# A change to a kernel

A Trainium2 kernel in raw Bass. Each change is traced through the code before it is run; then its result is given, and at the end why.

## The inputs

From the reference program:

~~~python
kernel_name = 'mk_xattn_ffn_d2_seqx_r4_66c015'
~~~

The reference program's inputs, by name, type and shape:

~~~text
x: float32 [2, 1024, 256]
ctx_768: float32 [2, 77, 192]
mask_BxS_bf1: bool [2, 1024]
mask_BxS2_bf1: bool [2, 77]
L0_xattn_Wq: float32 [256, 256]
L0_xattn_bq: float32 [256]
L0_xattn_Wkv: float32 [512, 192]
L0_xattn_bkv: float32 [512]
L0_xattn_Wo: float32 [256, 256]
L0_xattn_bo: float32 [256]
L0_ffn_Wg: float32 [8, 256]
L0_ffn_W1: float32 [8, 1024, 256]
L0_ffn_b1: float32 [8, 1024]
L0_ffn_Wo: float32 [256, 512]
L0_ffn_bo: float32 [256]
L1_xattn_Wq: float32 [256, 128]
L1_xattn_Wk: float32 [192, 128]
L1_xattn_Wv: float32 [192, 256]
L1_xattn_W_film_in: float32 [256, 512]
L1_xattn_b_film_in: float32 [512]
L1_xattn_W_film_out: float32 [256, 512]
L1_xattn_b_film_out: float32 [512]
L1_xattn_g_norm_in: float32 [256]
L1_xattn_b_norm_in: float32 [256]
L1_xattn_g_norm_out: float32 [256]
L1_xattn_b_norm_out: float32 [256]
L1_xattn_g_ffn: float32 [256]
L1_xattn_b_ffn: float32 [256]
L1_xattn_W1: float32 [256, 1024]
L1_xattn_b1: float32 [1024]
L1_xattn_W2: float32 [1024, 256]
L1_xattn_b2: float32 [256]
L1_xattn_log_dt: float32 [256]
L1_xattn_A_re: float32 [256, 64]
L1_xattn_A_im: float32 [256, 64]
L1_xattn_C_re: float32 [256, 64]
L1_xattn_C_im: float32 [256, 64]
L1_xattn_D_skip: float32 [256]
L1_xattn_mod_gate: float32 []
L1_ffn_w_gate: float32 [256, 8]
L1_ffn_w_expert: float32 [256, 256]
L1_ffn_b_expert: float32 [256]
~~~

## The kernel

This version passes the check below. Parts that the changes do not touch are left out, as marked.

~~~python
import math
from contextlib import ExitStack
import concourse.bass as bass
from concourse import mybir
P = 128
NB, L, D = 2, 1024, 256
NT, TB = NB * L // P, L // P
KD = D // P
BLK = 512
NBLK = NB * L // BLK
S2, DC = 77, 192
CC = DC // 2
# ... lines 13 to 17 left out
NE, HID0 = 8, 512
# ... lines 19 to 24 left out
BIAS_ROW = 96
NSEL = 2
# ... lines 27 to 32 stand in the diff
BROWS = 2 * 32 + NE
HUGE = 1.0e30
TAKEN = -3.0e38
ROUND = 1.5 * 2.0 ** 23
# ... lines 37 to 43 left out
AX = mybir.AxisListType.X
# ... lines 45 to 48 left out
    def done(self, ins):
        self.n += 1
        ins.then_inc(self.sem, 1)
    def settle(self):
        self.eng.wait_ge(self.sem, self.n)
def build(nc, d, out, last="F"):
    ctx = ExitStack()
    with ctx:
# ... lines 57 to 61 left out
        ps = ctx.enter_context(nc.psum_tensor("ps", [P, 8, BLK], F32))
        X = sb("X", [P, NT, D])
# ... lines 64 to 71 left out
        halfpi = sb("halfpi", [P, 1])
# ... lines 73 to 81 left out
        rows = sb("rows", [P, 9, D])
        BO0, BOF, GNI, BNI, GNO, BNO, B2, DSKIP, BEXP = range(9)
# ... lines 84 to 89 left out
        class Region:
            def __init__(self, at=0):
                self.at = at
            def take(self, *dims):
                n = math.prod(dims)
# ... lines 95 to 121 left out
        sig, gt, gT, yb = rb.take(2, HID0), rb.take(2, HID0), rb.take(2, 4, P), rb.take(2, D)
        rt = [rb.take(NT, NE) for _ in range(12)]
        r1 = [rb.take(NT) for _ in range(8)]
        r8 = [rb.take(NE) for _ in range(6)]
        pos = rb.take(NSEL, NT)
# ... lines 127 to 133 stand in the diff
        slotid = sb("slotid", [P, ST])
        teI = sb("teI", [P, ST], I32)
        lowhot, hihot = sb("lowhot", [P, 4, P], BF16), sb("hihot", [P, 4, 2, ST], BF16)
        b1r = sb("b1r", [BROWS, 2 * HID0], BF16)
        picked = sb("picked", [BROWS, ST], BF16)
        erow = sb("erow", [BROWS, 1])
        iota, pcol = sb("iota", [P, P]), sb("pcol", [P, 1])
        rk = Region()
        KS0r, KS0i, KSCr, KSCi = (rk.take(4, D) for _ in range(4))
        KS0n, KSCn = rk.take(D), rk.take(D)
# ... lines 144 to 149 stand in the diff
        rc = Region(keep_k)
        U, XIN = rc.take(NT, D), rc.take(NT, D)
# ... lines 152 to 180 left out
        lg, oh, fs = rf.take(NT, NE), rf.take(NT, NE), rf.take(8, NT, NE)
        r16 = rf.take(6, NT)
# ... lines 183 to 189 stand in the diff
            lnB_stats lnB_rstd zB_ready zTB_ps zTB_sb lgB_ps lgB_exp0 lgB_exp ohB_ready cntB_ps
            hot_ready table_ps route_ready w1all_in b1_zero b1_in b1r_ready z_out
            gx0 gx1 xTg_ps xTg_sb h_ps sig_ready g_ready gT_ps gT_sb yB_ps yB_ready ys0 ys1 gy0 gy1 xB_done
            kp_exp kp_par kv_arg mag_ready k_trig k_sin k_used k_ps k_sb k_out k_in w2_in wfilm_in ks_ps ks_sb ks_done
# ... lines 194 to 201 left out
        def load(eng, dst, src, signal):
            eng.dma_start(dst, src).then_inc(s[signal], 16)
# ... lines 204 to 213 left out
        def ln_stats(v, own, src, n, at, signal, bs=0):
# ... lines 215 to 225 left out
        def normalise(v, dst, src, k):
            return v.tensor_scalar(dst, src, mv[:, k, 0:1], rstd[:, k:k + 1], ALU.subtract, ALU.mult)
        def chan(i, c):
            v = kp[:, i, :].rearrange("p (j c) -> p j c", j=2)[:, :, c * 16:(c + 1) * 16]
            return v.unsqueeze(3).broadcast_to([P, 2, 16, R])
        def bank(i, n=BLK):
# ... lines 232 to 238 stand in the diff
            load(sp, desc8[:], d["c_desc8"].rearrange("p (a b) -> p a b", a=4), "consts_in")
            load(sp, ramps[:], d["c_ramps"].rearrange("p (a b) -> p a b", a=2), "consts_in")
            load(sp, wk0[:], chunked("wk0", 2), "wA_in")
# ... lines 242 to 249 stand in the diff
                load(sp, rows[:, i, :], prow(name), "rows_in")
            load(sp, wg0[:], chunked("wg0", KD), "wB_in")
            load(sp, wof[:], chunked("wof", 4), "wB_in")
            load(sp, erow[:], d["c_erow"], "wB_in")
            load(sp, slotid[:], d["c_slot"], "wB_in")
            for e in range(NE):
                load(sp, w1all[:, :, e, :], d["w1t"][e].rearrange("(k p) n -> p k n", p=P), "w1all_in")
            load(sp, wq1[:], d["wq1"], "wC_in")
            load(sp, wk1[:], chunked("L1_xattn_Wk", 2), "wC_in")
            load(sp, wv1[:], chunked("L1_xattn_Wv", 2), "wC_in")
            load(sp, mgate[:], d["mod_gate"].broadcast_to([P, 1]), "wC_in")
            load(sp, tmask8[:], d["text_mask"], "wC_in")
            load(sp, vmask8[:].rearrange("p b k -> p (b k)"),
                 d["vision_mask"].rearrange("b k -> (b k)").rearrange("(o n) -> o n", o=1).broadcast_to([P, NB * S2]),
                 "wC_in")
# ... lines 265 to 270 stand in the diff
                load(sp, kp[h * NS:(h + 1) * NS, 4, :],
                     d["L1_xattn_log_dt"][h * P:(h + 1) * P].rearrange("(o d) -> o d", o=1).broadcast_to([NS, P]),
# ... lines 273 to 281 stand in the diff
                        .then_inc(s["z_out"], 16)
                sp.wait_ge(s["k_sb"], 2 * KCH)
# ... lines 284 to 288 left out
            if "C" in stages:
                load(sp, wfilm[:, :, 0, :], chunked("L1_xattn_W_film_in", KD), "wfilm_in")
                load(sp, wfilm[:, :, 1, :], chunked("L1_xattn_W_film_out", KD), "wfilm_in")
                sp.wait_ge(s["vw_zero"], 1)
                for b in range(NB):
                    load(sp, VW[BIAS_ROW:BIAS_ROW + 1, b, :, :].rearrange("p a b -> p (a b)"), d["b_film"], "bfilm_in")
                for i in range(2):
                    sp.wait_ge(s[f"ys{i}"], 16 * ((ST + 1 - i) // 2))
                for b in range(NB):
                    for k in range(NSEL):
                        rowsb = scr_y[(k * NT + b * TB) * P:(k * NT + (b + 1) * TB) * P, :]
                        load(sp, yg[b][:, k, :, :], rowsb.rearrange("(t p) n -> p t n", p=P), f"gy{b}")
                load(sp, KL, scr_k.rearrange("(k p) n -> p k n", p=P), "k_in")
                load(sp, DF, d["c_dftf"].rearrange("(k p) n -> p k n", p=P), "dft_in")
                load(sp, w1, chunked("L1_xattn_W1", KD), "w2_in")
                load(sp, w2, chunked("L1_xattn_W2", HID1 // P), "w2_in")
                stage_end("sync", sp)
            if "D" in stages:
                load(sp, DI, d["c_dfti"].rearrange("(k p) n -> p k n", p=P), "dfi_in")
                stage_end("sync", sp)
            if "F" in stages:
                for t in range(NT):
                    sp.wait_ge(s["xF_ready"], t + 1)
                    sp.dma_start(out.rearrange("b (t p) n -> p (b t) n", p=P)[:, t, :], X[:, t, :]).then_inc(s["stored"], 16)
                sp.wait_ge(s["stored"], 16 * NT)
            else:
                if "E" in stages:
                    sp.wait_ge(s["xE_done"], NT)
                sp.dma_start(out.rearrange("b (t p) n -> p (b t) n", p=P), X[:]).then_inc(s["stored"], 16)
                sp.wait_ge(s["stored"], 16)
        @block.tensor
        def _(pe):
            def mm(o, l, r, first, final):
                return pe.matmul(o, l, r, start=first, stop=final)
            pe.wait_ge(s["consts_in"], 16 * 9)
            pe.wait_ge(s["wA_in"], 16 * 6)
# ... lines 325 to 330 left out
            for b in range(NB):
                for g in range(2):
                    for c in range(NCH):
# ... lines 334 to 336 left out
                            pe.wait_ge(s["vwo_sb"], n - 3)
                        mm(ps[0:m, 4 + n % 4, 0:D], vblk[:, g, b, c * P:c * P + m], wo0[:, g, :], True, True)\
# ... lines 339 to 344 stand in the diff
                    if n >= 2:
                        pe.wait_ge(s["zTA_sb"], n - 1)
# ... lines 347 to 361 left out
                for step in range(NU + 3):
# ... lines 363 to 380 left out
                    if 0 <= step - 3 < NU:
# ... lines 382 to 384 left out
                        if g == 0 and T >= 2:
                            pe.wait_ge(s["xA_done"], T - 1)
# ... lines 387 to 392 left out
            if "B" in stages:
                pe.wait_ge(s["wB_in"], 64)
# ... lines 395 to 417 left out
                pe.wait_ge(s["b1r_ready"], 3)
# ... lines 419 to 427 left out
                for st in range(ST + 2):
                    if st < ST:
                        u = st
# ... lines 431 to 434 left out
                        for half in range(2):
                            cols = slice(half * HID0, (half + 1) * HID0)
                            o = bank(2 * (u % 2) + half)
                            mm(o, picked[:, u:u + 1].broadcast_to([BROWS, P]), b1r[:, cols], True, False)
# ... lines 439 to 444 left out
                    if 0 <= st - 1 < ST:
                        u = st - 1
# ... lines 447 to 449 left out
                        for f in range(4):
                            ins = pe.transpose(ps[:, 4, f * P:(f + 1) * P], gt[:, u % 2, f * P:(f + 1) * P], ident[:])
                        ins.then_inc(s["gT_ps"], 1)
                    if 0 <= st - 2 < ST:
                        u = st - 2
                        pe.wait_ge(s["gT_sb"], u + 1)
                        if u:
                            pe.wait_ge(s["yB_ready"], u)
# ... lines 458 to 464 stand in the diff
                            pe.wait_ge(s["k_sb"], 2 * c + h)
                        half_rows = slice(64 * h, 64 * h + 64)
# ... lines 467 to 474 left out
            if "C" in stages:
                pe.wait_ge(s["wC_in"], 16 * 6)
# ... lines 477 to 513 left out
                for step in range(NT + 1):
# ... lines 515 to 518 left out
                    if 1 <= step <= 8:
                        m = step - 1
                        if m == 0:
                            pe.wait_ge(s["k_in"], 16)
                            pe.wait_ge(s["dft_in"], 16)
# ... lines 524 to 566 left out
            if "E" in stages:
                pe.wait_ge(s["wE_in"], 16 * 3)
# ... lines 569 to 631 left out
        def _(a):
# ... lines 633 to 635 left out
            for i in range(4):
                a.wait_ge(s["kv_ps"], i + 1)
                if i == 0:
                    a.wait_ge(s["wA_in"], 16 * 6)
                a.activation(kvT[:, i // 2, i % 2, :], bank(i, NB * S2), ACT.Identity,
                             bias=bias0[:, 1 + i // 2, i % 2:i % 2 + 1]).then_inc(s["kv_sb"], 1)
# ... lines 642 to 647 left out
            for b in range(NB):
# ... lines 649 to 653 left out
                for h in range(2):
                    for g in range(2):
                        n = (b * 2 + h) * 2 + g
                        a.wait_ge(s["qT_ps"], n + 1)
                        a.activation(qT[:, g, h * BLK:(h + 1) * BLK], bank(6 + n % 2), ACT.Identity,
                                     bias=bias0[:, 0, g:g + 1]).then_inc(s["qT_sb"], 1)
                NU = 2 * TB
                for step in range(NU + 2):
                    if step < NU:
                        u = b * NU + step
                        a.wait_ge(s["scores_read"], u + 1)
                        a.activation(Pb[:, u % 4, :], Pb[:, u % 4, :], ACT.Exp, scale=1.0 / math.sqrt(DH0))\
# ... lines 666 to 675 left out
            if "B" in stages:
                for n in range(NT):
# ... lines 678 to 680 left out
                    copy(zTB[:, n % 2, :, :], ps[:, n % 2, 0:D].rearrange("p (k c) -> p k c", k=KD)).then_inc(s["zTB_sb"], 1)
# ... lines 682 to 694 stand in the diff
                    a.wait_ge(s["xTg_ps"], u + 1)
                    if u >= 2:
# ... lines 697 to 702 stand in the diff
                        u = st
# ... lines 704 to 706 left out
                        a.activation(sig[:, u % 2, :], bank(2 * (u % 2) + 1), ACT.Sigmoid).then_inc(s["sig_ready"], 1)
                        if u + 1 < ST:
                            put_x(u + 1)
                    if 0 <= st - 1 < ST:
                        u = st - 1
                        a.wait_ge(s["gT_ps"], u + 1)
# ... lines 713 to 731 stand in the diff
                stage_end("scalar", a)
            if "C" in stages:
# ... lines 734 to 749 left out
                for n in range(NT + 1):
                    if n < NT:
# ... lines 752 to 754 left out
                        for h in range(H1):
                            a.activation(Ex[:, n % 2, h * S2:(h + 1) * S2], Sc[:, n % 2, h * S2:(h + 1) * S2], ACT.Exp,
                                         bias=smC[:, n % 2, 3, h:h + 1]).then_inc(s["exC"], 1)
# ... lines 758 to 762 left out
                        for h in range(H1):
                            a.activation(topx[:, n % 2, h, :], top[:, n % 2, h, :], ACT.Exp, bias=smC[:, n % 2, 3, h:h + 1],
# ... lines 765 to 786 left out
            if "E" in stages:
# ... lines 788 to 802 left out
                for i in range(NBLK):
                    for f in range(HID1 // P):
# ... lines 805 to 810 left out
                        a.activation(hT[:, f, :], bank(2 + n % 2), ACT.Gelu, bias=b1p[:, f:f + 1]).then_inc(s["hE_sb"], 1)
# ... lines 812 to 820 left out
        def _(p):
            own = Steps(p, s["own_p"])
            def add_oE(n):
# ... lines 824 to 841 stand in the diff
                    p.tensor_tensor(pv, pv, smA[:, u % 4, :].unsqueeze(2).broadcast_to([P, HG, S2]), ALU.mult)\
                        .then_inc(s["probs_norm"], 1)
            stage_end("gpsimd", p)
            if "B" in stages:
# ... lines 846 to 849 left out
                for st in range(ST + SCAT):
                    if st < ST:
                        if st >= 2:
                            p.wait_ge(s["xTg_ps"], st - 1)
                        p.indirect_dma_start(xg[:, st % 2, :], None, scr_z,
                                             bass.IndirectOffsetOnAxis(ap=idsU[:, st:st + 1], axis=0))\
                            .then_inc(s[f"gx{st % 2}"], 16)
                    if st >= SCAT:
                        u = st - SCAT
# ... lines 859 to 866 stand in the diff
                            p.tensor_tensor(dst.rearrange("p (j c) r -> p j c r", j=2), chan(6, c),
# ... lines 868 to 870 left out
            if "C" in stages:
# ... lines 872 to 880 left out
                for step in range(1, NT + 2):
# ... lines 882 to 891 left out
                    if step <= NT:
# ... lines 893 to 900 left out
                        p.tensor_scalar(xn[:, n % 2, :], U[:, n, :], mv[:, TB + n, 0:1], rstd[:, TB + n:TB + n + 1],
                                        ALU.subtract, ALU.mult).then_inc(s["xn_ready"], 1)
                stage_end("gpsimd", p)
            if "D" in stages:
                for b in range(NB):
# ... lines 906 to 916 left out
                    for t in range(TB):
                        T = b * TB + t
                        p.tensor_tensor(XIN[:, T, :], XIN[:, T, :], rows[:, DSKIP, :], ALU.mult).then_inc(s["xskip"], 1)
                stage_end("gpsimd", p)
            if "E" in stages:
                for T in range(NT):
                    p.tensor_tensor(X[:, T, :], X[:, T, :], rows[:, BNO, :], ALU.add).then_inc(s["xbE"], 1)
# ... lines 924 to 939 left out
        def _(v):
            own = Steps(v, s["own_v"])
            def tt(o, x, y, op):
                own.done(v.tensor_tensor(o, x, y, op))
            def ts(o, x, c1, c2, op0, op1=ALU.bypass):
                own.done(v.tensor_scalar(o, x, c1, c2, op0, op1) if c2 is not None else v.tensor_scalar(o, x, c1, None, op0))
            def stt(o, x, c, y, op0, op1):
                return v.scalar_tensor_tensor(out=o, in0=x, scalar=c, in1=y, op0=op0, op1=op1)
            def bc(x, n):
                return x.unsqueeze(2).broadcast_to([x.shape[0], x.shape[1], n])
            def earlier_tiles(a, b, totals):
# ... lines 951 to 955 left out
                while shift < NT:
                    own.done(v.tensor_copy(b[:, 0:shift, :], a[:, 0:shift, :]))
                    tt(b[:, shift:NT, :], a[:, shift:NT, :], a[:, 0:NT - shift, :], ALU.add)
# ... lines 959 to 964 stand in the diff
                    v.wait_ge(s["kv_sb"], 2 * i + g + 1)
                    for b in range(NB):
# ... lines 967 to 982 stand in the diff
                        v.wait_ge(s["scores_ready"], u + 1)
# ... lines 984 to 987 left out
                        v.tensor_tensor(Pb[:, u % 4, :].rearrange("p (c h k) -> p c h k", c=2, h=4), sv,
                                        mxA[:, u % 4, :].rearrange("p (c h) -> p c h", c=2).unsqueeze(3)
                                        .broadcast_to([P, 2, 4, S2]), ALU.subtract).then_inc(s["scores_read"], 1)
                    if 1 <= step <= NU:
# ... lines 992 to 995 left out
                        v.reciprocal(smA[:, u % 4, :], smA[:, u % 4, :]).then_inc(s["probs_sum"], 1)
                    if step >= 4 and step % 2 == 1:
                        T = b * TB + (step - 5) // 2
                        v.wait_ge(s["oA_ps"], 2 * T + 2)
                        v.wait_ge(s["xbA"], T + 1)
# ... lines 1001 to 1007 stand in the diff
                for i in range(2):
                    v.wait_ge(s["lnB_rstd"], i + 1)
# ... lines 1010 to 1078 stand in the diff
                def red(o, x, kind):
                    own.done(v.tensor_reduce(o, x, AX, kind))
                    own.settle()
                def tts(o, x, y, kind):
                    tt(o, x, y, kind)
                    own.settle()
                def recip(o, x):
                    own.done(v.reciprocal(o, x))
                    own.settle()
                red(r1[0], lgp, ALU.max)
                v.tensor_tensor(rt[0], lgp, bc(r1[0], NE), ALU.subtract).then_inc(s["lgB_exp0"], 1)
# ... lines 1090 to 1093 left out
                for r in range(2):
# ... lines 1095 to 1099 left out
                    if r == 0:
                        own.done(stt(rt[2], rt[4], -2.0, rt[2], ALU.mult, ALU.add))
# ... lines 1102 to 1104 left out
                ts(r1[6], r1[6], 1e-9, None, ALU.add)
                own.settle()
                recip(r1[7], r1[6])
                for k in range(NSEL):
                    tt(cw[:, k, :], r1[3 + k], r1[7], ALU.mult)
# ... lines 1110 to 1114 left out
                tts(rt[10], rt[10], rt[7], ALU.subtract)
                ts(r8[1], r8[0], 1.0 / P, (P - 1.0) / P + FLOOR, ALU.mult, ALU.add)
                own.settle()
                ts(r8[1], r8[1], ROUND, -ROUND, ALU.add, ALU.add)
# ... lines 1119 to 1125 left out
                tts(r8[4], end, r8[1], ALU.subtract)
                ts(r8[4], r8[4], float(P), None, ALU.mult)
# ... lines 1128 to 1132 left out
                ts(phi, pos, 1.0 / P, FLOOR, ALU.mult, ALU.add)
                own.settle()
                ts(phi, phi, ROUND, -ROUND, ALU.add, ALU.add)
                own.settle()
                own.done(stt(plo, phi, -float(P), pos, ALU.mult, ALU.add))
                own.settle()
                for n in range(NSEL * NT):
# ... lines 1140 to 1142 left out
                    ts(lowhot[:, n % 4, :], iota[:], plo[:, k, T:T + 1], None, ALU.is_equal)
                    ts(hihot[:, n % 4, 0, :], iota[:, 0:ST], phi[:, k, T:T + 1], float(k * NT + T + 1), ALU.is_equal, ALU.mult)
# ... lines 1145 to 1148 left out
                ts(te, te, NE - 1.0, None, ALU.min)
                own.settle()
                own.done(v.tensor_copy(teI[:], te))
                ts(picked[:], te[0:BROWS, :], erow[:, 0:1], None, ALU.is_equal)
                v.wait_ge(s["table_ps"], NSEL * NT)
                hi, lo = ps[:, 6, 0:ST], ps[:, 6, ST:2 * ST]
                ts(idw[0], lo, -float(P), None, ALU.add)
                own.settle()
                own.done(stt(idw[1], hi, float(P), idw[0], ALU.mult, ALU.add))
                own.done(stt(idw[2], hi, 0.0, slotid[:], ALU.is_equal, ALU.mult))
                ts(idw[3], hi, NT + 0.5, -float(NT * P), ALU.is_ge, ALU.mult)
                own.settle()
                tt(idw[2], idw[2], idw[1], ALU.add)
                tt(idw[3], idw[3], idw[1], ALU.add)
                own.settle()
                own.done(v.tensor_copy(destU[:], idw[2]))
                ts(idw[3], idw[3], 0.0, None, ALU.max)
# ... lines 1166 to 1168 left out
                def turns4(o, r):
                    ts(r, o, ROUND, -ROUND, ALU.add, ALU.add)
                    own.settle()
                    tt(o, o, r, ALU.subtract)
                    own.settle()
                    return stt(r, o, -1.0, o, ALU.mult, ALU.max)
                def quads(x):
# ... lines 1176 to 1181 stand in the diff
                        v.wait_ge(s["sig_ready"], u + 1)
                        if u >= 2:
                            v.wait_ge(s["gT_ps"], u - 1)
                        v.tensor_tensor(gt[:, u % 2, :], bank(2 * (u % 2)), sig[:, u % 2, :], ALU.mult).then_inc(s["g_ready"], 1)
                    if st >= 2:
                        u = st - 2
                        v.wait_ge(s["yB_ps"], u + 1)
                        if u >= 2:
# ... lines 1190 to 1199 stand in the diff
                    elif part == 4:
                        v.wait_ge(s["k_sin"], 2 * c + 2)
# ... lines 1202 to 1204 left out
                    elif part == 5:
                        tt(quads(tk[0]), quads(flat(Pi)), chan(17, c), ALU.mult)
                        tt(quads(tk[1]), quads(flat(Pr)), chan(17, c), ALU.mult)
                        own.settle()
                    elif part == 6:
                        tt(quads(flat(Pr)), quads(flat(Pr)), chan(16, c), ALU.mult)
                        tt(quads(flat(Pi)), quads(flat(Pi)), chan(16, c), ALU.mult)
                        own.settle()
                    elif part == 7:
                        tt(flat(Pr), flat(Pr), tk[0], ALU.subtract)
                        v.tensor_tensor(flat(Pi), flat(Pi), tk[1], ALU.add).then_inc(s["k_used"], 1)
                    elif part == 8:
                        own.done(stt(flat(Qi), flat(Qr), -1.0, tk[2], ALU.mult, ALU.mult))
# ... lines 1218 to 1220 left out
            if "C" in stages:
                v.wait_ge(s["wC_in"], 16 * 6)
                v.memset(VW[:], 0.0).then_inc(s["vw_zero"], 1)
                for b in range(NB):
                    ts(maskb[:, b, :].rearrange("p (h k) -> p h k", h=H1),
                       vmask8[:, b, :].unsqueeze(1).broadcast_to([P, H1, S2]), HUGE, -HUGE, ALU.mult, ALU.add)
                ts(tmask, tmask8[:], 1.0 / H1, None, ALU.mult)
# ... lines 1228 to 1232 left out
                def add_experts(b):
                    v.wait_ge(s[f"gy{b}"], 32)
                    for t in range(TB):
                        T = b * TB + t
                        own.done(stt(X[:, T, :], yg[b][:, 0, t, :], cw[:, 0, T:T + 1], X[:, T, :], ALU.mult, ALU.add))
                    for t in range(TB):
                        T = b * TB + t
                        v.wait_ge(own.sem, own.n - TB + t + 1)
                        stt(X[:, T, :], yg[b][:, 1, t, :], cw[:, 1, T:T + 1], X[:, T, :], ALU.mult, ALU.add)\
# ... lines 1242 to 1244 left out
                for b in range(NB):
                    for io in range(2):
                        v.wait_ge(s["prepC_ps"], 7 + 2 * b + io + 1)
                        ts(VW[0:S2, b, io, :], ps[0:S2, 2 * b + io, :], mgate[0:S2, 0:1], None, ALU.mult)
                        one = VW[BIAS_ROW:BIAS_ROW + 1, b, io, :]
                        ts(one, one, mgate[BIAS_ROW:BIAS_ROW + 1, 0:1], None, ALU.mult)
                        own.settle()
                        ts(one[:, 0:D], one[:, 0:D], 1.0, None, ALU.add)
                        own.settle()
                        if io == 0:
                            r97 = slice(0, BIAS_ROW + 1)
                            sc, sh = VW[r97, b, 0, 0:D], VW[r97, b, 0, D:2 * D]
                            tt(xn[r97, 0, :], sc, rows[r97, BNI, :], ALU.mult)
                            own.settle()
                            tt(sh, sh, xn[r97, 0, :], ALU.add)
                            tt(sc, sc, rows[r97, GNI, :], ALU.mult)
                            own.settle()
                        v.nop().then_inc(s["prepC_v"], 1)
                def front_u(b):
                    ln_stats(v, own, lambda j: X[:, b * TB + j, :], TB, 0, "lnC_stats")
                    v.wait_ge(s["lnC_rstd"], b + 1)
                    for t in range(TB):
                        normalise(v, U[:, b * TB + t, :], X[:, b * TB + t, :], t).then_inc(s["u_ready"], 1)
# ... lines 1268 to 1274 left out
                for step in range(NT + 1):
# ... lines 1276 to 1279 left out
                    if n < NT:
# ... lines 1281 to 1283 left out
                        stt(S, bank(2 + n % 2, SW), 1.0 / math.sqrt(DH1), maskb[:, n // TB, :], ALU.mult, ALU.add)\
                            .then_inc(s["sC_read"], 1)
                        v.wait_ge(s["sC_read"], n + 1)
                    if n:
                        q_ = smC[:, 1 - par]
                        v.wait_ge(s["ex_sum"], 4 * n)
                        own.done(v.reciprocal(q_[:, 1, :], q_[:, 0, :]))
# ... lines 1291 to 1310 left out
                    if n:
                        E = Ex[:, 1 - par, :]
                        v.wait_ge(s["weighted"], n)
                        stt(E, Rk[:, 1 - par, :], TAKEN / 1.5, E, ALU.is_le, ALU.mult).then_inc(s["attn_ready"], 1)
                    if 1 <= step <= 8:
                        m = step - 1
                        v.wait_ge(s["ks_sb"], m + 1)
                        stt((KSCr, KSCi)[m // 4][:, m % 4, :], (KS0r, KS0i)[m // 4][:, m % 4, :], sgn[:, 0:1],
# ... lines 1319 to 1327 left out
            if "D" in stages:
                for b in range(NB):
                    for m in range(4):
# ... lines 1331 to 1335 left out
                        for r, (kr, ki) in enumerate(((KS0r[:, m, :], KS0i[:, m, :]), (KS0i[:, m, :], k0n),
                                                      (KSCr[:, m, :], KSCi[:, m, :]), (KSCi[:, m, :], kcn))):
                            tt(Y(r), x0r, kr, ALU.mult)
                            tt(T(r), x0i, ki, ALU.mult)
                        own.settle()
                        for r in range(4):
                            tt(Y(r), Y(r), T(r), (ALU.subtract, ALU.add)[r % 2])
                        own.settle()
                        v.wait_ge(s["pr_p"], 4 * (n + 1))
                        tt(Y(2), Y(2), pt_[:, 0, :], ALU.add)
                        tt(Y(3), Y(3), pt_[:, 2, :], ALU.add)
                        own.settle()
                        tt(Y(2), Y(2), pt_[:, 1, :], ALU.subtract)
                        v.tensor_tensor(Y(3), Y(3), pt_[:, 3, :], ALU.add).then_inc(s["yf_ready"], 1)
                    for t in range(TB):
# ... lines 1351 to 1354 left out
                        tt(T, XIN[:, n, :], ps[:, 4 + n % 2, 0:D], ALU.add)
# ... lines 1356 to 1362 left out
            if "E" in stages:
# ... lines 1364 to 1382 left out
                def norm_E(n):
# ... lines 1384 to 1388 left out
                    v.tensor_tensor(oE[:, n % 2, :], oE[:, n % 2, :], rows[:, GNO, :], ALU.mult).then_inc(s["oE_ready"], 1)
                def front_F(i):
# ... lines 1391 to 1395 left out
                    for t in range(4):
                        normalise(v, zF[:, t, :], X[:, 4 * i + t, :], 4 + t).then_inc(s["zF_ready"], 1)
# ... lines 1398 to 1417 left out
            if "F" in stages:
# ... lines 1419 to 1423 left out
                v.tensor_tensor(fs[:, 0], lg, bc(r16[:, 0, :], NE), ALU.subtract).then_inc(s["lgF"], 1)
# ... lines 1425 to 1445 left out
                for T in range(NT):
                    stt(X[:, T, :], yF[:, T, :], r16[:, 5, T:T + 1], X[:, T, :], ALU.mult, ALU.add).then_inc(s["xF_ready"], 1)
# ... lines 1448 to 1510 left out
~~~

## The check

Each version is built for the chip and then run in the instruction-level simulator with its race detector on. The run must end, and the outputs must be finite and agree with the reference within bounds. A version can fail by a data race, a semaphore race, a deadlock, NaN or inf, wrong values, a read of memory that it has not written, or a refusal by the build. The simulator fills memory that was never written with NaN and refuses most reads of bytes that still belong to an earlier tile.

## Change 1, to the kernel above

~~~diff
--- before.py
+++ after.py
@@ -27,6 +27,7 @@
 ST = (NSEL * NB * L + NE * (P - 1)) // P
 FLOOR = -0.5 + 1.0 / 512
 KCH, KPARTS = 4, 9
+KOFF = 2
 KW = 32
 ARENA = 37216
 SCAT = 4
@@ -127,7 +128,6 @@
         phi, plo = rb.take(NSEL, NT), rb.take(NSEL, NT)
         ends8, te = rb.take(ST, NE), rb.take(ST)
         idw = [rb.take(ST) for _ in range(4)]
-        b1s = [x.rearrange("p a b -> p (a b)") for x in (sig, gt)]
         assert rb.at <= ARENA - KD * NE * 2 * HID0
         cw = sb("cw", [P, NSEL, NT])
         idsU, destU = sb("idsU", [P, ST], U32), sb("destU", [P, ST], U32)
@@ -144,6 +144,7 @@
         DF = rk.take(4, L)
         keep_k = rk.at
         kp = sb("kp", [P, 20, P])
+        b1s = [kp[:, 8 * i:8 * i + 8, :].rearrange("p a b -> p (a b)") for i in range(2)]
         tmpD = kp[:].rearrange("p a b -> p (a b)").rearrange("p (a b) -> p a b", b=D)
         rw = Region(ARENA - 3 * 2048)
         wfilm, w1, w2 = rw.take(KD, 2, 2 * D), rw.take(KD, HID1), rw.take(HID1 // P, D)
@@ -183,7 +184,7 @@
         scr_z = nc.dram_tensor("scr_z", [NT * P, D], F32, kind="Internal").ap()
         scr_y = nc.dram_tensor("scr_y", [(NSEL * NT + ST) * P, D], F32, kind="Internal").ap()
         scr_k = nc.dram_tensor("scr_k", [L, D], F32, kind="Internal").ap()
-        names = """x_in consts_in wA_in wB_in wC_in wE_in rows_in kparam_in dft_in
+        names = """x_in0 x_in1 consts_in wA_in wB_in wC_in wE_in rows_in kparam_in dft_in
             own_v own_p own_a stage_end acc_added
             lnA_stats lnA_rstd zA_ready zTA_ps zTA_sb qT_ps qT_sb kv_ps kv_sb kblk_ready vwo_ps vwo_sb
             scores_ready scores_read probs_exp probs_sum probs_norm pt_ps pt_sb oA_ps xA_done xbA
@@ -232,7 +233,6 @@
             return ps[:, i, 0:n]
         @block.sync
         def _(sp):
-            load(sp, X[:], d["x"].rearrange("b (t p) n -> p (b t) n", p=P), "x_in")
             for dst, name in ((ident, "c_ident"), (tri, "c_tri"), (mask16, "c_mask16"), (mask32, "c_mask32"),
                               (sgn, "c_sgn"), (iota, "c_iota"), (pcol, "c_pcol")):
                 load(sp, dst[:], d[name], "consts_in")
@@ -242,8 +242,13 @@
             load(sp, wv0[:], chunked("wv0", 2), "wA_in")
             load(sp, ctxT[:], chunked("ctxT", 2), "wA_in")
             load(sp, bias0[:], d["bias0"].rearrange("p (a k) -> p a k", a=3), "wA_in")
+            load(sp, X[:, 0:TB, :], d["x"].rearrange("b (t p) n -> p (b t) n", p=P)[:, 0:TB, :], "x_in0")
             load(sp, wq0[:], chunked("wq0", KD), "wA_in")
             load(sp, wo0[:], chunked("wo0", KD), "wA_in")
+            load(sp, X[:, TB:NT, :], d["x"].rearrange("b (t p) n -> p (b t) n", p=P)[:, TB:NT, :], "x_in1")
+            sp.wait_ge(s["b1_zero"], 1)
+            for i in range(3):
+                load(sp, b1s[0][32 * i:32 * i + NE, :], d["b1e"], "b1_in")
             for i, name in enumerate(("L0_xattn_bo", "L0_ffn_bo", "L1_xattn_g_norm_in", "L1_xattn_b_norm_in",
                                       "L1_xattn_g_norm_out", "L1_xattn_b_norm_out", "L1_xattn_b2",
                                       "L1_xattn_D_skip", "L1_ffn_b_expert")):
@@ -265,6 +270,7 @@
             load(sp, b1[:], d["b1"], "wE_in")
             load(sp, gb_ffn[:], d["gb_ffn"].rearrange("p (a k) -> p a k", a=2), "wE_in")
             load(sp, wx[:], chunked("wx", KD), "wE_in")
+            sp.wait_ge(s["b1r_ready"], 3)
             for i, name in enumerate(("k_are", "k_aim", "k_cre", "k_cim")):
                 load(sp, kp[:, i, :], d[name], "kparam_in")
             for h in range(2):
@@ -273,9 +279,6 @@
                      "kparam_in")
             stage_end("sync", sp)
             if "B" in stages:
-                sp.wait_ge(s["b1_zero"], 1)
-                for i in range(3):
-                    load(sp, b1s[0][32 * i:32 * i + NE, :], d["b1e"], "b1_in")
                 for i in range(NBLK):
                     sp.wait_ge(s["zB_ready"], 4 * i + 4)
                     sp.dma_start(scr_z.rearrange("(t p) n -> p t n", p=P)[:, 4 * i:4 * i + 4, :], zB[:, 4 * i:4 * i + 4, :])\
@@ -339,6 +342,8 @@
                             .then_inc(s["vwo_ps"], 1)
             pe.wait_ge(s["vwo_sb"], 4 * NCH)
             for b in range(NB):
+                if b:
+                    pe.wait_ge(s["xA_done"], TB)
                 for t in range(TB):
                     n = b * TB + t
                     pe.wait_ge(s["zA_ready"], n + 1)
@@ -458,7 +463,7 @@
                         for f in range(4):
                             ins = mm(ps[:, 5, 0:D], gT[:, u % 2, f, :], wof[:, f, :], f == 0, f == 3)
                         ins.then_inc(s["yB_ps"], 1)
-                    c, h = st // KPARTS - 1, st % KPARTS
+                    c, h = (st - KOFF) // KPARTS - 1, (st - KOFF) % KPARTS
                     if 0 <= c < KCH and h < 2:
                         pe.wait_ge(s["k_used"], 2 * (c + 1))
                         if 2 * c + h:
@@ -682,13 +687,6 @@
                     if n == 4:
                         a.wait_ge(s["kparam_in"], 16 * 6)
                         a.activation(kp[:, 5, :], kp[:, 4, :], ACT.Exp).then_inc(s["kp_exp"], 1)
-                a.wait_ge(s["kp_par"], 1)
-                a.activation(kp[:, 8, :], kp[:, 6, :], ACT.Tanh, scale=0.5).then_inc(s["kp_exp"], 1)
-                a.wait_ge(s["kp_par"], 2)
-                two_pi = 2 * math.pi
-                own.done(a.activation(kp[:, 10, :], kp[:, 7, :], ACT.Sin, scale=two_pi))
-                own.done(a.activation(kp[:, 11, :], kp[:, 9, :], ACT.Sin, scale=-two_pi, bias=halfpi[:]))
-                a.activation(kp[:, 12, :], kp[:, 7, :], ACT.Sin, scale=math.pi).then_inc(s["kp_exp"], 1)
                 a.wait_ge(s["lgB_exp0"], 1)
                 a.activation(rt[1], rt[0], ACT.Exp).then_inc(s["lgB_exp"], 1)
                 def put_x(u):
@@ -697,6 +695,14 @@
                         a.wait_ge(s["h_ps"], u - 1)
                     copy(xTg[:, u % 2, :, :].rearrange("p k c -> p (k c)"), ps[:, 6, 0:D])\
                         .then_inc(s["xTg_sb"], 1)
+                two_pi = 2 * math.pi
+                def coef_functions():
+                    a.wait_ge(s["kp_par"], 1)
+                    a.activation(kp[:, 8, :], kp[:, 6, :], ACT.Tanh, scale=0.5).then_inc(s["kp_exp"], 1)
+                    a.wait_ge(s["kp_par"], 2)
+                    own.done(a.activation(kp[:, 10, :], kp[:, 7, :], ACT.Sin, scale=two_pi))
+                    own.done(a.activation(kp[:, 11, :], kp[:, 9, :], ACT.Sin, scale=-two_pi, bias=halfpi[:]))
+                    a.activation(kp[:, 12, :], kp[:, 7, :], ACT.Sin, scale=math.pi).then_inc(s["kp_exp"], 1)
                 put_x(0)
                 for st in range(ST + 2):
                     if st < ST:
@@ -713,19 +719,21 @@
                         if u >= 2:
                             a.wait_ge(s["yB_ps"], u - 1)
                         copy(gT[:, u % 2, :, :].rearrange("p f c -> p (f c)"), bank(4)).then_inc(s["gT_sb"], 1)
-                    c, part = st // KPARTS, st % KPARTS
+                    if st == 0:
+                        coef_functions()
+                    c, part = (st - KOFF) // KPARTS, (st - KOFF) % KPARTS
                     if 1 <= c <= KCH and part < 2:
                         a.wait_ge(s["k_ps"], 2 * (c - 1) + part + 1)
                         rowsk = slice(64 * part, 64 * part + 64)
                         copy(KT[rowsk, :, (c - 1) * 16:c * 16].rearrange("p b c -> p c b"),
                              ps[rowsk, 7, :].rearrange("p (c b) -> p c b", b=R)).then_inc(s["k_sb"], 1)
-                    if c < KCH and part == 2:
+                    if 0 <= c < KCH and part == 2:
                         a.wait_ge(s["k_trig"], 2 * c + 2)
                         for i in range(2):
                             own.done(a.activation(tk[2 * i], tk[2 * i], ACT.Sin, scale=two_pi))
                             ins = a.activation(tk[2 * i + 1], tk[2 * i + 1], ACT.Sin, scale=-two_pi, bias=halfpi[:])
                             ins.then_inc(s["k_sin"], 1)
-                    if c < KCH and part == 3:
+                    if 0 <= c < KCH and part == 3:
                         a.wait_ge(s["kv_arg"], 2 * c + 2)
                         for mag in (Pr, Qr):
                             a.activation(mag, mag, ACT.Exp).then_inc(s["mag_ready"], 1)
@@ -824,18 +832,25 @@
                 p.wait_ge(s["oE_ready"], n + 1)
                 p.wait_ge(s["xbE"], n + 1)
                 p.tensor_tensor(X[:, n, :], X[:, n, :], oE[:, n % 2, :], ALU.add).then_inc(s["xE_done"], 1)
+            p.memset(b1s[0], 0.0).then_inc(s["b1_zero"], 1)
             own.done(p.memset(neghalf[:], -0.5))
             own.done(p.memset(ones[:], 1.0))
             own.done(p.memset(halfpi[:], math.pi / 2))
             own.settle()
-            p.wait_ge(s["rows_in"], 16 * 9)
-            for b in range(NB):
+            def front_A(b):
                 ln_rstd(p, own, TB, 0, "lnA_stats", b + 1, "lnA_rstd")
                 p.wait_ge(s["zA_ready"], (b + 1) * TB)
-                for t in range(TB):
-                    T = b * TB + t
-                    p.tensor_tensor(X[:, T, :], X[:, T, :], rows[:, BO0, :], ALU.add).then_inc(s["xbA"], 1)
+                if b == 0:
+                    p.wait_ge(s["rows_in"], 16 * 9)
+            def bias_A(T):
+                p.tensor_tensor(X[:, T, :], X[:, T, :], rows[:, BO0, :], ALU.add).then_inc(s["xbA"], 1)
+            front_A(0)
+            for b in range(NB):
                 for st in range(2 * TB):
+                    if b == 0 and st == 7:
+                        front_A(1)
+                    if st % 2 == 0:
+                        bias_A(b * TB + st // 2)
                     u = b * 2 * TB + st
                     p.wait_ge(s["probs_sum"], u + 1)
                     pv = Pb[:, u % 4, :].rearrange("p (h k) -> p h k", h=HG)
@@ -859,8 +874,8 @@
                         p.wait_ge(s["yB_ready"], u + 1)
                         p.indirect_dma_start(scr_y, bass.IndirectOffsetOnAxis(ap=destU[:, u:u + 1], axis=0),
                                              yb[:, u % 2, :], None).then_inc(s[f"ys{u % 2}"], 16)
-                    c, part = st // KPARTS, st % KPARTS
-                    if c < KCH and part == 2:
+                    c, part = (st - KOFF) // KPARTS, (st - KOFF) % KPARTS
+                    if 0 <= c < KCH and part == 2:
                         if c:
                             p.wait_ge(s["k_ps"], 2 * c)
                         for i, dst in enumerate((Pr, Qr)):
@@ -959,6 +974,17 @@
                     own.settle()
                     a, b, shift = b, a, 2 * shift
                 return a
+            v.wait_ge(s["b1_in"], 48)
+            for i in range(3):
+                x, rest = b1s[i % 2], b1s[(i + 1) % 2]
+                if i == 1:
+                    own.done(v.tensor_copy(b1r[32:64, :], x[32:64, :]))
+                part = slice(64 if i else 0, BROWS)
+                v.tensor_copy(b1r[part, :], x[part, :]).then_inc(s["b1r_ready"], 1)
+                v.wait_ge(s["b1r_ready"], i + 1)
+                if i < 2:
+                    tt(rest[part, :], x[part, :], b1r[part, :], ALU.subtract)
+                    own.settle()
             v.wait_ge(s["consts_in"], 16 * 9)
             for i in range(2):
                 for g in range(2):
@@ -967,16 +993,20 @@
                         v.tensor_tensor((kblk, vblk)[i][:, g, b, :].rearrange("p (h k) -> p h k", h=HG),
                                         kvT[:, i, g, b * S2:(b + 1) * S2].unsqueeze(1).broadcast_to([P, HG, S2]),
                                         bc(mask16[:], S2), ALU.mult).then_inc(s["kblk_ready"], 1)
-            v.wait_ge(s["x_in"], 16)
-            for b in range(NB):
+            def front_A(b):
+                v.wait_ge(s[f"x_in{b}"], 16)
                 ln_stats(v, own, lambda j: X[:, b * TB + j, :], TB, 0, "lnA_stats")
                 v.wait_ge(s["lnA_rstd"], b + 1)
                 if b:
                     v.wait_ge(s["zTA_ps"], TB)
                 for t in range(TB):
                     normalise(v, zA[:, t, :], X[:, b * TB + t, :], t).then_inc(s["zA_ready"], 1)
+            front_A(0)
+            for b in range(NB):
                 NU = 2 * TB
                 for step in range(NU + 4):
+                    if b == 0 and step == 8:
+                        front_A(1)
                     if step < NU:
                         u = b * NU + step
                         sv = ps[:, 2 * (u % 2):2 * (u % 2) + 2, 0:BW].rearrange("p c (h k) -> p c h k", k=S2)
@@ -1001,7 +1031,6 @@
                         v.tensor_tensor(X[:, T, :], X[:, T, :], ps[:, 6 + T % 2, 0:D], ALU.add).then_inc(s["xA_done"], 1)
             stage_end("vector", v)
             if "B" in stages:
-                v.memset(b1s[0], 0.0).then_inc(s["b1_zero"], 1)
                 for i in range(2):
                     ln_stats(v, own, lambda j: X[:, i * TB + j, :], TB, TB * i, "lnB_stats")
                     v.wait_ge(s["lnB_stats"], i + 1)
@@ -1010,69 +1039,6 @@
                     for t in range(TB):
                         n = i * TB + t
                         normalise(v, zB[:, n, :], X[:, n, :], n).then_inc(s["zB_ready"], 1)
-                v.wait_ge(s["b1_in"], 48)
-                for i in range(3):
-                    x, rest = b1s[i % 2], b1s[(i + 1) % 2]
-                    if i == 1:
-                        own.done(v.tensor_copy(b1r[32:64, :], x[32:64, :]))
-                    part = slice(64 if i else 0, BROWS)
-                    v.tensor_copy(b1r[part, :], x[part, :]).then_inc(s["b1r_ready"], 1)
-                    v.wait_ge(s["b1r_ready"], i + 1)
-                    if i < 2:
-                        tt(rest[part, :], x[part, :], b1r[part, :], ALU.subtract)
-                        own.settle()
-                ARE, AIM, CRE, CIM, LOGDT, DT, AR, TURN, TH, ABS, SIN, COS, SINH = range(13)
-                q = lambda i: kp[:, i, :]
-                def op(o, x, y, kind):
-                    tt(q(o), q(x), q(y), kind)
-                    own.settle()
-                def turns(o, r, x):
-                    ts(r, x, ROUND, -ROUND, ALU.add, ALU.add)
-                    own.settle()
-                    tt(o, x, r, ALU.subtract)
-                    own.settle()
-                v.wait_ge(s["kparam_in"], 16 * 6)
-                v.wait_ge(s["kp_exp"], 1)
-                v.tensor_tensor(q(AR), q(DT), q(ARE), ALU.mult).then_inc(s["kp_par"], 1)
-                op(13, DT, AIM, ALU.mult)
-                ts(q(13), q(13), 1 / (2 * math.pi), None, ALU.mult)
-                own.settle()
-                turns(q(TURN), q(14), q(13))
-                stt(q(ABS), q(TURN), -1.0, q(TURN), ALU.mult, ALU.max).then_inc(s["kp_par"], 1)
-                v.wait_ge(s["kp_exp"], 2)
-                ts(q(13), q(TH), -1.0, 1.0, ALU.mult, ALU.add)
-                own.settle()
-                own.done(v.reciprocal(q(14), q(13)))
-                own.settle()
-                own.done(stt(q(14), q(TH), 2.0, q(14), ALU.mult, ALU.mult))
-                own.settle()
-                ts(q(15), q(14), 1.0, None, ALU.add)
-                v.wait_ge(s["kp_exp"], 3)
-                own.done(stt(q(16), q(SINH), -2.0, q(SINH), ALU.mult, ALU.mult))
-                op(17, 14, COS, ALU.mult)
-                op(16, 16, 17, ALU.add)
-                op(17, 15, SIN, ALU.mult)
-                op(13, ARE, ARE, ALU.mult)
-                op(18, AIM, AIM, ALU.mult)
-                op(13, 13, 18, ALU.add)
-                own.done(v.reciprocal(q(13), q(13)))
-                op(14, 16, ARE, ALU.mult)
-                op(15, 17, AIM, ALU.mult)
-                op(18, 17, ARE, ALU.mult)
-                op(19, 16, AIM, ALU.mult)
-                op(14, 14, 15, ALU.add)
-                op(18, 18, 19, ALU.subtract)
-                op(14, 14, 13, ALU.mult)
-                op(18, 18, 13, ALU.mult)
-                op(16, CRE, 14, ALU.mult)
-                op(15, CIM, 18, ALU.mult)
-                op(17, CRE, 18, ALU.mult)
-                op(19, CIM, 14, ALU.mult)
-                op(16, 16, 15, ALU.subtract)
-                op(17, 17, 19, ALU.add)
-                ts(q(16), q(16), 2.0, None, ALU.mult)
-                ts(q(17), q(17), 2.0, None, ALU.mult)
-                own.settle()
                 v.wait_ge(s["lgB_ps"], NT)
                 lgp = bank(2, NT * NE).rearrange("p (t e) -> p t e", e=NE)
                 desc16 = desc8[:, 0, :].unsqueeze(1).broadcast_to([P, NT, NE])
@@ -1176,6 +1142,60 @@
                     return x.rearrange("p (j c k) -> p j c k", j=2, k=R)
                 def flat(x):
                     return x.rearrange("p c k -> p (c k)")
+                ARE, AIM, CRE, CIM, LOGDT, DT, AR, TURN, TH, ABS, SIN, COS, SINH = range(13)
+                q = lambda i: kp[:, i, :]
+                def op(o, x, y, kind):
+                    tt(q(o), q(x), q(y), kind)
+                    own.settle()
+                def turns(o, r, x):
+                    ts(r, x, ROUND, -ROUND, ALU.add, ALU.add)
+                    own.settle()
+                    tt(o, x, r, ALU.subtract)
+                    own.settle()
+                def coefficients():
+                    v.wait_ge(s["kparam_in"], 16 * 6)
+                    v.wait_ge(s["kp_exp"], 1)
+                    v.tensor_tensor(q(AR), q(DT), q(ARE), ALU.mult).then_inc(s["kp_par"], 1)
+                    op(13, DT, AIM, ALU.mult)
+                    ts(q(13), q(13), 1 / (2 * math.pi), None, ALU.mult)
+                    own.settle()
+                    turns(q(TURN), q(14), q(13))
+                    stt(q(ABS), q(TURN), -1.0, q(TURN), ALU.mult, ALU.max).then_inc(s["kp_par"], 1)
+                def more_coefficients():
+                    v.wait_ge(s["kp_exp"], 2)
+                    ts(q(13), q(TH), -1.0, 1.0, ALU.mult, ALU.add)
+                    own.settle()
+                    own.done(v.reciprocal(q(14), q(13)))
+                    own.settle()
+                    own.done(stt(q(14), q(TH), 2.0, q(14), ALU.mult, ALU.mult))
+                    own.settle()
+                    ts(q(15), q(14), 1.0, None, ALU.add)
+                    v.wait_ge(s["kp_exp"], 3)
+                    own.done(stt(q(16), q(SINH), -2.0, q(SINH), ALU.mult, ALU.mult))
+                    op(17, 14, COS, ALU.mult)
+                    op(16, 16, 17, ALU.add)
+                    op(17, 15, SIN, ALU.mult)
+                    op(13, ARE, ARE, ALU.mult)
+                    op(18, AIM, AIM, ALU.mult)
+                    op(13, 13, 18, ALU.add)
+                    own.done(v.reciprocal(q(13), q(13)))
+                    op(14, 16, ARE, ALU.mult)
+                    op(15, 17, AIM, ALU.mult)
+                    op(18, 17, ARE, ALU.mult)
+                    op(19, 16, AIM, ALU.mult)
+                    op(14, 14, 15, ALU.add)
+                    op(18, 18, 19, ALU.subtract)
+                    op(14, 14, 13, ALU.mult)
+                    op(18, 18, 13, ALU.mult)
+                    op(16, CRE, 14, ALU.mult)
+                    op(15, CIM, 18, ALU.mult)
+                    op(17, CRE, 18, ALU.mult)
+                    op(19, CIM, 14, ALU.mult)
+                    op(16, 16, 15, ALU.subtract)
+                    op(17, 17, 19, ALU.add)
+                    ts(q(16), q(16), 2.0, None, ALU.mult)
+                    ts(q(17), q(17), 2.0, None, ALU.mult)
+                    own.settle()
                 for st in range(ST + 2):
                     if st < ST:
                         u = st
@@ -1190,10 +1210,14 @@
                             v.wait_ge(s[f"ys{u % 2}"], 16 * (u // 2))
                         v.tensor_tensor(yb[:, u % 2, :], ps[:, 5, 0:D], rows[:, BOF, :], ALU.add)\
                             .then_inc(s["yB_ready"], 1)
-                    c, part = st // KPARTS, st % KPARTS
+                    c, part = (st - KOFF) // KPARTS, (st - KOFF) % KPARTS
                     if c >= KCH:
                         continue
-                    if part < 2:
+                    if st == 0:
+                        coefficients()
+                    elif st == 1:
+                        more_coefficients()
+                    elif part < 2:
                         ang = tk[2 * part]
                         tts(quads(ang), chan(TURN, c), ramps[:, part, :].unsqueeze(1).unsqueeze(1).broadcast_to([P, 2, 16, R]), ALU.mult)
                         turns4(ang, tk[2 * part + 1]).then_inc(s["k_trig"], 1)
~~~

### Trace

1. Hunks in order.
 - `KOFF = 2` is added.
 - `b1s` moves from `sig`/`gt` to `kp[:, 0:8]` and `kp[:, 8:16]`.
 - `x_in` becomes `x_in0`/`x_in1`. SP loads X in two halves, after the constants.
 - SP waits `b1_zero` and loads `b1_in` early. It waits `b1r_ready` 3 before the `kparam_in` loads.
 - PE gets `wait_ge(xA_done, TB)` for b=1. The k-chunk counters on PE, ACT, Pool and Vector shift by KOFF.
 - ACT's coefficient functions move into st==0 of the expert loop.
 - Pool does the b1 memset first. `front_A(1)` runs at st==7, and `bias_A` is spread over even st.
 - Vector does the b1 split first. `front_A(1)` runs at step 8, and the kp coefficients move to st==0 and st==1 of the expert loop.

2. b1 buffers. `kp[:, 8*i:8*i+8, :]` is 8·128 = 1024 fp32, which is 2·HID0, the width of `b1r`. The Pool memset covers all 128 partitions of `b1s[0]` and increments `b1_zero`. SP waits 1, then writes rows 0–7, 32–39 and 64–71. Vector waits `b1_in` 48, all three DMAs at 16 each, so the full count is met.
 - i=0: rows 0:72 are copied to b1r; `wait b1r_ready 1`; the remainder goes to `b1s[1]` rows 0:72; settle.
 - i=1: b1r[32:64] is copied from `b1s[1]`, then 64:72; the remainder goes to `b1s[0]` 64:72; settle.
 - i=2: 64:72 is copied; `b1r_ready` 3.
 Every byte read has a writer. The two inputs of each subtract start in one quadrant (0 or 64).

3. Does kp get its parameters while the split still uses it? SP's `sp.wait_ge(s["b1r_ready"], 3)` precedes the loads of kp 0–4. The third copy is the last reader of `b1s[0]`, and `b1s[1]` was last read by the i=1 instructions, settled before it. ACT's first kp write, kp[5], waits `kparam_in` 96, thus after the same point. The b1r[32:64] copy carries only `own_v`, but the settle at the end of i=1 precedes the third copy, so PE's wait for `b1r_ready` 3 covers it.

4. Can the early waits cycle? Pool's memset waits on nothing printed before it. SP needs only `b1_zero`; Vector needs only `b1_in`; SP's later wait needs only Vector's split. `rows_in` loads follow the b1 loads, and Pool waits for them after `zA_ready` 8. `wA_in` still counts wk0, wv0, ctxT, bias0, wq0, wo0 = 6, and `consts_in` still counts 7+2 = 9. No cycle.

5. X halves. Vector `front_A(b)` waits `x_in{b}` 16 before reading tiles 8b..8b+7. Pool touches tile T in `bias_A` only after `zA_ready` 8 (b=0) or 16 (b=1), hence after load, statistics and normalise. Another waiter on the old name `x_in` could sit in left-out lines; none is printed.

6. `front_A(1)` meeting point. Vector before step 8 has issued steps 0–7: `scores_read` up to 8, `probs_sum` up to 7 (u = step−1), and adds T=0 (step 5) and T=1 (step 7). Pool before st 7 has done st 0–6, needing `probs_sum` 1..7, all available. Step 7 needs `oA_ps` 4, so probs of units 2 and 3, from Pool st 2 and 3; it needs `xbA` 2, from `bias_A(1)` at st 2. Pool then waits for the second statistics; Vector sends them and waits `lnA_rstd` 2; Pool answers, then waits `zA_ready` 16. Vector waits `zTA_ps` 8, already reached because PE transposes all eight tiles of b=0 before its step loop. Neither waits on something behind the other's wait.

7. Are `mv` and `rstd` slots 0–7 overwritten while b=0 uses them? Pool's `front_A(0)` waits `zA_ready` 8 before returning, so its second rstd write follows the b=0 normalises. Vector's second statistics follow `scores_ready` 8, which PE produces after waiting `zA_ready` up to 8. `zA` slots are freed by the `zTA_ps` 8 wait.

8. With zA of b=1 ready early, may PE transpose into PSUM banks that b=0 still uses? The banks of those transposes are left out. The added `pe.wait_ge(s["xA_done"], TB)` demands the add of T=7, at Vector step (T−5 form) 5+14 = 19, the last of NU+4 = 20. By then all sixteen `scores_read` reads and all oA reads of b=0 are past, and ACT's pt copies precede the oA matmuls. PE has finished its 19 steps, needing nothing from b=1, so the wait can be met. This replaces the order that the late `zA_ready` used to give.

9. Bias counts. `bias_A(b*TB + st//2)` at st = 0,2,..,14 gives T in ascending order, 16 increments. Vector at step 5 wants `xbA` 1, at step 19 wants 8; Pool reaches these at st 0 and st 14. For b=1, T=8 needs `xbA` 9, issued at Pool's st 0 of b=1. Closed.

10. Expert loop, st 0 and 1. ACT st=0: sigmoid, `put_x(1)`, then `coef_functions`, waiting `kp_par` 1 and 2. Vector st=0: `sig_ready` 1, gate product, then `coefficients()`, needing `kparam_in` 96 and `kp_exp` 1 from ACT's n==4; it issues `kp_par` 1 and 2 with no wait for `kp_exp` 2. Vector st=1 first waits `sig_ready` 2, which ACT issues at st=1 after its functions; those need only Vector's st=0. Then `more_coefficients` takes `kp_exp` 2 and 3. `put_x(1)` needs only PE's transpose of the second gathered tile, as before. No cycle appears. `halfpi` reaches ACT through Pool's settle, `lnA_rstd`, Vector and `kp_par`.

11. Shifted counters, ST = 5112//128 = 39. At st 0 and 1, c = −1 (part 7, 8): ACT and Pool test `0 <= c`, PE has c = −2, and Vector's first branches take these steps. c=0 starts at st 2 on all four. Vector c=3 part 8 is st 37. PE c=3 h=0,1 is st 38, 39, within ST+2 = 41. ACT's c=4 parts 0,1 are also st 38, 39. So `k_sb` reaches 8, which SP waits for. Mid-way, Pool c=1 part 2 is st 13 and wants `k_ps` 2, given by PE at st 11 and 12.

12. Does Pool read `chan(6, c)` before Vector writes it? For c=0 the printed code has no direct wait. Earlier, AR was written before routing ended; now it is written inside the loop. Pool's read is at st = 4. Since SCAT = 4, that same st first runs `p.wait_ge(s["yB_ready"], u + 1)` with u=0. `yB_ready` 1 is Vector's st=2, after `more_coefficients` waited `kp_exp` 2, which ACT issued only after `kp_par` 1, the completion of AR. So the read is ordered.

13. Do the Pool's later st values stall others? ACT st=5 wants `kv_arg` 2 from Pool st=4, which wants `yB_ready` 1 from Vector st=2. Vector st=3 finishes `k_trig` 2, ACT st=4 uses it, Vector part 4 is st 6. Vector reads chan(16) and chan(17) at st 7 and 8, after the final settle of st 1. Closed.

14. Weighing. Every removed order has a printed replacement. The riskiest access is Pool's first read of kp[6] at st=4, closed by `yB_ready` 1; next is PE's b=1 transposes, closed by `xA_done` 8. Residual doubt lies in left-out lines (scratch in `ln_stats`, other users of `x_in`). The forecast is a pass.

Verdict before the run: it passes the check (chance of passing: 85 in 100).

### Result

The version passed the check.

## Why change 1 passed

A near version failed with a data race:

~~~text
PsumBankConflict: PSUM bank conflict (core 0): PE WRITE(ps) and the earlier DVE READ(ps) both use PSUM bank 6, partitions 0-31, and nothing orders them: the earlier instruction is DVE instruction #133 and engine PE is only synchronized with DVE instructions through #132.
Prior Instruction I-7269 : DVE TensorTensor wait:S[xbA]>=7 out=[dt.float32@X_set+1536:[[4096, 128], [1, 256]]] in=[dt.float32@X_set+1536:[[4096, 128], [1, 256]], dt.float32@ps_set+3072:[[4096, 128], [1, 256]]] op=AluOpType.add  update:S[xA_done]++1
[cut]
~~~

From that version to this one:

~~~diff
--- before.py
+++ after.py
@@ -343,4 +343,6 @@
             pe.wait_ge(s["vwo_sb"], 4 * NCH)
             for b in range(NB):
+                if b:
+                    pe.wait_ge(s["xA_done"], TB)
                 for t in range(TB):
                     n = b * TB + t
~~~

The place most easily broken is the reuse of PSUM banks 6 and 7 when PE starts b=1. Vector's `front_A(1)` now runs at step 8, so `zA_ready` can pass 8 while six of the first batch's eight adds (T=2 to T=7), which read `ps[:, 6 + T % 2, 0:D]`, are still to come. Before the change, Vector normalised b=1 only after its whole b=0 loop, so PE's `zA_ready` wait for tile 8 covered every add.

The near version lacks `pe.wait_ge(s["xA_done"], TB)` under `if b:`. Its message names the add with `X_set+1536` (1536/256: T=6), `xbA>=7` and `ps_set+3072` (3072/512: bank 6). PE's printed wait for T=7, `xA_done` T−1 = 6, reaches the adds through T=5 only, which fits "only synchronized with DVE instructions through #132" against #133. The PE writer is not printed; the b=1 q projections use these banks too, since ACT reads those from `bank(6 + n % 2)`.

Waiting for 8 covers T=6 and T=7. It cannot stall: PE has then issued all b=0 work, and the last add comes at step 19 of b=0. The deciding rule is in the message: nothing orders two engines on one bank and quadrant. The Trainium skill agrees, for different addresses in the bank too.

On a chip. No chip run of this version is shown, and a pass in the simulator leaves that open.

The trace in hindsight. The forecast was right. Step 8 decided it: the early `zA_ready` removes an order that the added `xA_done` wait of 8 restores, with the last add at step 19. It did not use the printed `bank(6 + n % 2)`, which shows the clash without the left-out transpose banks. One clause of step 11 is false: c=0 starts at st 2 on ACT, Pool and Vector only; PE's `(st - KOFF) // KPARTS - 1` puts its c=0 at st 11, which the step's later counts use. Recounted: 72 rows, `ST` = 39, Pool's first `chan(6, c)` read at st 4 behind `yB_ready` 1, and PE's last chunk at st 38 and 39 all hold. Step 5's doubt about another `x_in` waiter, and the scratch use inside `ln_stats`, rested on left-out lines; the pass settles them for the simulator. Step 8's remark on ACT's pt copies and step 10's on PE's second gathered tile also leaned on left-out lines.

To carry over. When a producer's stage is moved earlier to overlap the previous batch, list which bank reuses its old late signal was ordering, and check that the consumer now waits for the last reader of those banks, not just the reader a few tiles back.
